# A change to a kernel

A Trainium2 kernel in raw Bass. Each change is traced through the code before it is run; then its result is given, and at the end why.

## The inputs

From the reference program:

~~~python
kernel_name = 'mk_gnn_preln_d2_gnn_r8_870605'
_drawn_inputs = setup_inputs
def setup_inputs(seed: int=0):
    np.random.seed(seed)
    _w = jnp.asarray
    def _rec_inputs():
        import jax
        import jax.numpy as jnp
        _gk = jax.random.key(seed)
        x = -0.0003019 + 1 * jax.random.normal(jax.random.fold_in(_gk, 1), (2500, 1024), jnp.float32)
        src = jax.random.randint(jax.random.fold_in(_gk, 2), (80000,), 0, 2500, jnp.int32)
        dst = jnp.minimum((2500 * jax.random.uniform(jax.random.fold_in(_gk, 3), (80000,)) ** 2.0).astype(jnp.int32), 19999)
        _o = jnp.argsort(dst, stable=True)
        src = src[_o]
        dst = dst[_o]
        edge_weight = jax.random.uniform(jax.random.fold_in(_gk, 13), (80000,), jnp.float32, 0.0, 0.999998)
        return (x, src, dst, edge_weight)
    x, src, dst, edge_weight = _rec_inputs()
    def _L0_gnn_setup():
        import jax, jax.numpy as jnp
        import numpy as np
        N_NODES = 2500
        N_EDGES = 40000
        F_IN = 1024
        F_OUT = 1024
        key = jax.random.key(seed)
        k1, k2, k3, k4, k5 = jax.random.split(key, 5)
        x = jax.random.normal(k1, (N_NODES, F_IN), dtype=jnp.float32)
        std = 1.0 / np.sqrt(F_OUT)
        W = jax.random.uniform(k2, (F_IN, F_OUT), minval=-std, maxval=std, dtype=jnp.float32)
        edge_w = jax.random.uniform(k3, (N_EDGES,), dtype=jnp.float32)
        src = jax.random.randint(k4, (N_EDGES,), 0, N_NODES, dtype=jnp.int32)
        dst = jax.random.randint(k5, (N_EDGES,), 0, N_NODES, dtype=jnp.int32)
        return {'x': x, 'W': W, 'edge_w': edge_w, 'src': src, 'dst': dst}
    _L0_gnn_all = _L0_gnn_setup()
    _L0_gnn_in = {k: v for k, v in _L0_gnn_all.items() if k in ('W',)}
    del _L0_gnn_all
    def _L1_gnn_setup():
        import jax, jax.numpy as jnp
        import numpy as np
        N = 2500
        E = 40000
        D_IN = 1024
        D_OUT = 1024
        key = jax.random.key(seed)
        k1, k2, k3, k4 = jax.random.split(key, 4)
        x = jax.random.normal(k1, (N, D_IN), dtype=jnp.float32)
        edge_index = jax.random.randint(k2, (2, E), 0, N, dtype=jnp.int64)
        W = jax.random.normal(k3, (D_OUT, D_IN), dtype=jnp.float32) * (1.0 / np.sqrt(D_IN))
        b = jax.random.normal(k4, (D_OUT,), dtype=jnp.float32) * 0.01
        return {'x': x, 'edge_index': edge_index, 'W': W, 'b': b}
    _L1_gnn_all = _L1_gnn_setup()
    _L1_gnn_in = {k: v for k, v in _L1_gnn_all.items() if k in ('W', 'b')}
    del _L1_gnn_all
    return {'x': x, 'src': src, 'dst': dst, 'edge_weight': edge_weight, 'L0_gnn_W': _L0_gnn_in['W'], 'L1_gnn_W': _L1_gnn_in['W'], 'L1_gnn_b': _L1_gnn_in['b']}
def setup_inputs(seed=0):
    import zlib
    import numpy as np
    out = dict(_drawn_inputs(seed))
    spreads = {}
    factors = {'L1_gnn_b': 37.236}
    for name, (base, spread) in spreads.items():
        noise = np.random.default_rng([zlib.crc32(name.encode()), seed]).standard_normal(out[name].shape)
        drawn = base * np.exp(spread * noise) if base else spread * noise
        out[name] = jnp.asarray(drawn.astype(out[name].dtype))
    for name, factor in factors.items():
        out[name] = (out[name] * factor).astype(out[name].dtype)
    return out
~~~

## The kernel

This version passes the check below. Parts that the changes do not touch are left out, as marked.

~~~python
from contextlib import ExitStack
import concourse.bass as bass
from concourse import mybir
def gnn_two_layers(nc, x, src, dst, edge_weight, w0, w1, b1, out):
    f32, i32, f16 = mybir.dt.float32, mybir.dt.int32, mybir.dt.float16
    ALU = mybir.AluOpType
    ACT = mybir.ActivationFunctionType
    AX = mybir.AxisListType
    P = 128
    N, D = x.shape
    E = src.shape[0]
    T = -(-N // P)
# ... lines 13 to 18 left out
    QPT = 8
    NQ = T * QPT
    RQ = P // QPT
    PRE = 2
    PQ = PRE * QPT
    QB = 64
    VB = QPT * QB
# ... lines 26 to 33 left out
    KD = D // P
    H = D // 2
    F = 4
    FS = 2
    NCK, CW, RW, CP2 = 5, 500, 125, 512
    HJ, HK, LJ, LK = 5, 4, 2, 10
    BPC = CW // RW
# ... lines 41 to 44 left out
    C_DOWN = 0.5
# ... lines 46 to 48 left out
    assert E == NCH * P and NCH == EP * J and EP <= P and T % 4 == 0 and D == 2 * 512
    assert N == NCK * CW == T * RW and NW == VB + 4 * (NQ - QB)
    VA = QPT * PQ
# ... lines 52 to 55 left out
    x1_dram = nc.dram_tensor("x1_scratch", [P + N, D], f32, kind="Internal").ap()[P:P + N, :]
    w_dram = nc.dram_tensor("w_scratch", [2, D, D], f16, kind="Internal").ap()
    c_dram = nc.dram_tensor("c_scratch", [2, T * P, T * P], f16, kind="Internal").ap()
    a_dram = nc.dram_tensor("a_scratch", [2, PQ, P, SW], f16, kind="Internal").ap()
    deg_dram = nc.dram_tensor("deg_scratch", [T, P], f32, kind="Internal").ap()
    ctx = ExitStack()
    with ctx:
# ... lines 63 to 66 left out
        h = sb("h", [P, T, D], f32)
        wmat = sb("wmat", [P, 2, KD, D], f16)
# ... lines 69 to 72 left out
        aux = sb("aux", [P, 6 * D], f16)
# ... lines 74 to 76 left out
        xt = sb("xt", [P, 2, D], f32)
# ... lines 78 to 85 left out
        deg = sb("deg", [P, 2 * T], f32)
        dinv = sb("dinv", [P, 2 * T], f32)
        dinv_s = sb("dinv_s", [P, T], f32)
        dinv_u = sb("dinv_u", [P, T], f32)
# ... lines 90 to 95 left out
        own_w = sb("own_w", [P, 2, NT], f16)
        chunk_no = sb("chunk_no", [P, J + 1], f32)
        WIN, AGG, TP, WO = [ctx.enter_context(nc.psum_tensor(f"pair{i}", [P, 1024], f32)) for i in range(4)]
        agg_s = aux[:, 0:2 * D].rearrange("p (q d) -> p q d", q=2)
        agg_t = aux[:, 2 * D:4 * D].rearrange("p (q k d) -> p q k d", q=2, k=KD)
        wstage = aux[:, 4 * D:6 * D].rearrange("p (a q f) -> p a q f", a=2, q=2)
        bank = [WIN[:, 0:512], WIN[:, 512:1024]]
        s_tot = scale
        def hpart(t, q):
            return h[:, t, q * H:(q + 1) * H].bitcast(f16)
        def wts(b):
            return area[:, b * T * P:(b + 1) * T * P].bitcast(f16).rearrange("p (q d k) -> p q d k", q=2, k=T)
        STG = 2 * T * P
        def quad_of(b, q):
            return wts(b).rearrange("p z d k -> p z (d k)")[:, :, q * SW:(q + 1) * SW]
        def c_stage(s):
            return area[:, STG + s * SW:STG + (s + 1) * SW]
        PARK = STG + 2 * SW
        parked = area[:, PARK:PARK + SW].bitcast(f16).rearrange("p (z x) -> p z x", z=2)
        early_second = area[:, PARK + SW:PARK + 3 * SW // 2].bitcast(f16)
        def second_of(s):
            a = STG + 4 * SW + s * SW // 2
            return area[:, a:a + SW // 2].bitcast(f16)
        c_parts = area[:, PARK + 3 * SW // 2:PARK + 5 * SW // 2].bitcast(f16).rearrange("p (z k d) -> p z k d", z=2, k=T)
        QH = 4
        CST = 4
        def c_half(b):
            return aux[:, b * 2 * T * QH * RQ:(b + 1) * 2 * T * QH * RQ].rearrange("p (z k d) -> p z k d", z=2, k=T)
        neg_early = area[:, PARK + 5 * SW // 2:PARK + 5 * SW // 2 + VA // 2].bitcast(f16)
        def by_source(a):
# ... lines 126 to 133 stand in the diff
            return area[:, 0:2 * KD * CW // 2].bitcast(f16).rearrange("p (f q s) -> p f q s", f=KD, q=2)[:, f, q]
        bias_b = area[:, KD * CW:KD * CW + D]
        s_acc = own_w[:].rearrange("p a t -> p (a t)").bitcast(f32)[:, 0:CW]
        w_nat = h[:, T - KD:T, :]
        def hs(t):
            return agg_s if t % 2 == 0 else xt[:, 0, :].bitcast(f16).rearrange("p (q d) -> p q d", q=2)
        def h_t(t):
            return agg_t if t % 2 == 0 else xt[:, 1, :].bitcast(f16).rearrange("p (q k d) -> p q k d", q=2, k=KD)
        def h2_tmp(t):
            return (area[:, 0:D], area[:, D:2 * D],
                    aux[:, 0:2 * D].bitcast(f32), aux[:, 2 * D:4 * D].bitcast(f32))[t % 4]
        def rows_of(n):
            return 2 if n < QB else 4
        def hot(s, r):
            cs = P + 3 * r * T
            return slots[:, s * SS:s * SS + 8 * cs].rearrange("p (t c) -> p t c", c=cs)
        hot_b = slots[:, 2 * SS:2 * SS + GS].rearrange("p (t c) -> p t c", c=CS)
        def twice(a, shape):
            return a.unsqueeze(len(shape) - 1).to_broadcast(shape)
        def win(pair, w, r):
            return pair[:, w * 64 * r:w * 64 * r + 3 * r * T]
        def sums_in(pair, r, f):
            return pair[:].rearrange("p (w x) -> p w x", x=64 * r)[:, :, f * r * T:(f + 1) * r * T]
        def by_window(a, r):
            return a.rearrange("p (w x) -> p w x", x=r * T)
        CP = T * P // F
        etab_c = etab[:, 0:CP * F].rearrange("p (c f) -> p c f", f=F)
        def nat(n, dt=f32):
            a = area[0:EP, n * J * P:(n + 1) * J * P]
            return a.bitcast(dt) if dt != f32 else a
# ... lines 164 to 266 left out
        c_out = [sem(f"c_out{s}") for s in range(2)]
        a_in = [sem(f"a_in{s}") for s in range(2)]
        deg_ready = sem("deg_ready")
        deg_out = sem("deg_out")
        degu_in = sem("degu_in")
        degu_ready = sem("degu_ready")
        dinv2_ready = sem("dinv2_ready")
# ... lines 274 to 285 left out
        x1_in = [sem(f"x1_in{g}") for g in range(6)]
# ... lines 287 to 303 left out
        def sums_of(c, f):
            pair, half = ((WIN, TP, AGG, WO)[f // 2], f % 2) if c == 0 else ((AGG, 0), (AGG, 1), (TP, 0))[f % 3]
            return pair[:, half * H:half * H + CW]
# ... lines 307 to 317 left out
        PRE_STEPS = steps_before(PQ)
        assert PRE_STEPS % 2 == 0 and all(len(touches_of(n)) % 8 == 0 for n in range(PQ))
        def steps_used(n):
            return steps_before(n) if isinstance(n, int) and n < PQ else n + PRE_STEPS - PQ
# ... lines 322 to 329 left out
        def windows_of(n, r):
            return n * QPT if r == 2 else n * 4 + VB - 4 * QB
# ... lines 332 to 336 left out
        PAST = NQ // 2 + QB // 2 + PRE_STEPS - PQ
# ... lines 338 to 354 left out
        ROW_AT, HOTS_AT, SELECT_AT, TABLE_AT = 5, 6, 9, 16
        OWN_AT = {7: (0, 0), 8: (0, 1), 10: (1, 0), 11: (1, 1), 12: (2, 0), 13: (2, 1), 14: (3, 0), 15: (3, 1)}
        SCRATCH_AT = sorted([ROW_AT, SELECT_AT, *OWN_AT])
        def scratch_uses(t):
            return sum(at < t for at in SCRATCH_AT)
# ... lines 360 to 363 left out
        def _(sp):
# ... lines 365 to 393 left out
            c_rows = [c_dram[z].rearrange("(k p) d -> p k d", p=P) for z in range(2)]
# ... lines 395 to 398 left out
            def park_counts(n):
                sp.wait_ge(c_lo, n + 1)
                for z in range(2):
                    sp.dma_start(c_rows[z][:, :, n * RQ:(n + 1) * RQ], c_parts[:, z]).then_inc(c_out[0], 16)
# ... lines 403 to 407 left out
            def store_counts(td, b):
                at = sp.snap(td * P + b * QH * RQ) if not isinstance(td, int) else td * P + b * QH * RQ
                sp.wait_ge(c_lo, QPT * td + QH * (b + 1))
                for z in range(2):
                    sp.dma_start(c_rows[z][:, :, bass.ds(at, QH * RQ)],
                                 c_half(b)[:, z]).then_inc(c_out[b], 16)
            for w in range(PQ):
# ... lines 415 to 432 left out
            sp.wait_ge(sup_out, T)
            sp.dma_start(xt[:, 0, :], x[0:P, :]).then_inc(xt_in[0], 16)
            park_quad(PQ - 1)
            park_counts(PQ - 1)
            fetch_parked(1)
            for k in range(2):
                sp.wait_ge(w_out[k], 16 * KD)
            def load_w1(f, q):
                at = bass.ds(f * P, P)
                sp.dma_start_transpose(wmat[:, q, :, at], w_dram[q, at, :]).then_inc(w1_in, 16)
            def store_x1(i, e, rows_n=P):
                td = 2 * i + e
                sp.wait_ge(x1_ready, td + 1 + X1_FROM)
                sp.dma_start(x1_dram[bass.ds(td * P, rows_n), :], xt[0:rows_n, e, :]).then_inc(x1_out[e], 16)
            def load_rows_of_next(i, e, rows_n=P, before=True):
                td = 2 * i + e
                if before:
                    sp.wait_ge(stats_ready, td)
                    sp.wait_ge(x1_out[1 - e], 16 * (i + e))
                sp.dma_start(xt[0:rows_n, 1 - e, :],
                             x[P:N, :][bass.ds(td * P, rows_n), :]).then_inc(xt_in[1 - e], 16)
            def first_layer(i, e, before=True, quads=True, rows_n=P):
                td = 2 * i + e
                if quads:
                    store_counts(td + 1, 0)
                if before:
                    store_x1(i - 1 + e, 1 - e)
                load_rows_of_next(i, e, rows_n, before=before)
                if quads:
# ... lines 462 to 468 stand in the diff
                    ctlo_in[j], 16)
            def load_x1(g):
                t0, n = X1_GROUPS[g]
                sp.dma_start(h[:, t0:t0 + n, :],
                             x1_dram[t0 * P:(t0 + n) * P, :].rearrange("(t p) d -> p t d", p=P)).then_inc(x1_in[g], 16)
            first_layer(0, 0, before=False, quads=False)
            first_layer(0, 1)
            first_layer(1, 0)
            last = T // 2 - 1
            with sp.Fori(1, last - 1) as j:
                first_layer(j, 1)
                load_w1(j - 1, 0)
                first_layer(j + 1, 0)
                load_w1(j - 1, 1)
            first_layer(last - 1, 1)
            load_w1(last - 2, 0)
            first_layer(last, 0, rows_n=LAST)
            load_w1(last - 2, 1)
# ... lines 487 to 492 stand in the diff
            sp.dma_start(deg_dram.rearrange("t p -> p t"), deg[:, 0:T], allow_slow_non_contiguous=True).then_inc(deg_out, 16)
            sp.wait_ge(win_lo, NQ)
            sp.wait_ge(c_out[0], 32 * (PQ + T - PRE))
            sp.wait_ge(c_out[1], 32 * (T - PRE))
            for s in range(2):
                sp.wait_ge(x1_out[s], 16 * last)
# ... lines 499 to 505 stand in the diff
                    sp.dma_start(deg[0:RW, T:2 * T], flat[0:N].rearrange("(t p) -> p t", p=RW),
                                 allow_slow_non_contiguous=True).then_inc(degu_in, 16)
            sp.wait_ge(agg_ready, T)
            sp.wait_ge(x1_out[0], 16 * (T // 2))
            load_x1(4)
            store_x1(last, 1, LAST)
            load_first_parts(0, HJ - 1)
            sp.wait_ge(x1_out[1], 16 * (T // 2))
            sp.dma_start(h[0:LAST, T - 1, :], x1_dram[(T - 1) * P:N, :]).then_inc(x1_in[5], 16)
            for j in range(LJ):
                load_second_parts(0, j)
            sp.dma_start(bias_b, b1.rearrange("(a n) -> a n", a=1).to_broadcast([P, D])).then_inc(b_in, 16)
            ROW_PARTS = ((0, RW // 16 * 16), (RW // 16 * 16, RW))
            def load_rows(m):
                e = m % 2
                need(sp, y_out[e], 32 * (m // 2))
                for a, b in ROW_PARTS:
                    sp.dma_start(xt[a:b, e, :], x1_dram[m * RW + a:m * RW + b, :]).then_inc(xr_in[e], 16)
            def store_last():
                m, e = T - 1, (T - 1) % 2
                for k in range(2):
                    sp.wait_ge(y_ready, m + k + 1)
                    for a, b in ROW_PARTS:
                        sp.dma_start(out[m * RW + a:m * RW + b, k * H:(k + 1) * H],
                                     xt[a:b, e, k * H:(k + 1) * H]).then_inc(y_out[e], 16)
            def store_tile(m):
                e = m % 2
                sp.wait_ge(y_ready, m + 1)
                for a, b in ROW_PARTS:
                    sp.dma_start(out[m * RW + a:m * RW + b, :], xt[a:b, e, :]).then_inc(y_out[e], 16)
# ... lines 536 to 538 left out
            for c in range(NCK):
                for b in range(BPC):
                    m = BPC * c + b
                    if c + 1 < NCK and b == 0:
                        sp.wait_ge(agg2_ready, KD * (c + 1))
                        sp.wait_ge(acc_ready, c + 1)
                        for j in range(HJ):
                            load_first_parts(c + 1, j)
# ... lines 547 to 558 left out
        def _(pool):
# ... lines 560 to 584 left out
            falls = [(n * QPT + w + 1, chunks_of(n, w)) for n in range(PQ) for w in range(QPT)]
# ... lines 586 to 594 left out
            pool.memset(deg[:], 1.0).then_inc(const_done, 1)
# ... lines 596 to 615 left out
            pool.tensor_scalar(half_ident, ident[:], C_DOWN, None, ALU.mult).then_inc(more_consts, 1)
# ... lines 617 to 632 left out
            def own_step(k, s, of=None):
                pool.wait_ge(hots_ready, k - 1)
                at = bass.ds(((k if of is None else of) - PRE_STEPS) * 8, 8)
                pool.tensor_copy(fbuf[:, s, 0:2], twice(own_k[:, :, at], [P, 2, 8, 2])).then_inc(own_fields, 1)
                pool.tensor_copy(fbuf[:, s, 2:4], twice(own_w[:, :, at], [P, 2, 8, 2])).then_inc(own_fields, 1)
# ... lines 638 to 643 left out
                pool.tensor_tensor(second_parts, by_source(c_stage(s)), first_parts, ALU.subtract).then_inc(c_lo, 1)
            def counts_of(n, td, q, first=False):
                sum_counts(n, q % CST)
                if not first:
                    last_left(n - 1, (q - 1) % QPT)
            def last_left(n, q):
                at = slice(q % QH * RQ, (q % QH + 1) * RQ)
                half = c_half(q // QH)
                counts_left(n, q % CST, half[:, 0, :, at], half[:, 1, :, at])
            def early_sum(n):
                sum_counts(n, n % 2)
            def early_left(n):
                counts_left(n, n % 2, c_parts[:, 0], c_parts[:, 1])
            pool.wait_ge(more_consts, 3)
            fields_of(0)
            for t in range(STEP0, T):
                w = t - STEP0
                if w < PQ:
                    if w > 0:
                        early_sum(w - 1)
                    if w + 1 < PQ:
                        fields_of(w + 1)
                    else:
                        pool.wait_ge(own_ready, len(OWN_AT))
                        own_step(PRE_STEPS, 0)
                    if w > 0:
                        early_left(w - 1)
                if t == max(W1_AT):
                    pool.wait_ge(wlo_ready, 2 * KD)
# ... lines 673 to 685 stand in the diff
                own_tile(td, 2)
            with pool.Fori(QB // QPT, T - 1) as td:
# ... lines 688 to 696 stand in the diff
        def _(dve):
            steps = [0]
            def chain(ins):
                steps[0] += 1
                ins.then_inc(dve_step, 1)
                dve.wait_ge(dve_step, steps[0])
            def moments(g):
                t0, n = X_GROUPS[g]
                dve.wait_ge(x_in[g], 16)
                if t0 + n == T:
                    dve.wait_ge(x_in[g + 1], 16)
                for t in range(t0, t0 + n):
                    for k in range(2):
                        last = nc.vector.bn_stats(stats[:, t, 6 * k:6 * k + 6], h[:, t, k * H:(k + 1) * H])
                chain(last)
                for t in range(t0, t0 + n):
                    last = nc.vector.bn_aggr(mv[:, t, :], stats[:, t, :])
                chain(last)
                at = slice(t0, t0 + n)
                nc.vector.tensor_scalar(scale[:, at], mv[:, at, 1], EPS, None, ALU.add).then_inc(var_ready, 1)
            def scale_shift(g):
                t0, n = X_GROUPS[g]
                dve.wait_ge(std_ready, g + 1)
                at = slice(t0, t0 + n)
                chain(nc.vector.reciprocal(scale[:, at], scale[:, at]))
                chain(nc.vector.tensor_scalar(scale[:, at], scale[:, at], H_UP, None, ALU.mult))
                nc.vector.scalar_tensor_tensor(shift[:, at], mv[:, at, 0], -1.0, scale[:, at],
                                               ALU.mult, ALU.mult).then_inc(norm_ready, 1)
            dve.sem_inc(x1_ready, X1_FROM)
# ... lines 726 to 755 left out
            unscale = sc[:, 16:18]
# ... lines 757 to 769 left out
            chain(nc.vector.tensor_scalar(unscale[:, 0:1], low[:, 2:3], wscale[:, 3:4], 1.0 / SUP_UP, ALU.mult, ALU.mult))
# ... lines 771 to 827 left out
            def steps_by_quad(a, b, cum, spare):
                n = b - a
                for v0, v1, per, n0 in ((a, min(b, VB), QPT, a // QPT), (max(a, VB), b, 4, QB)):
# ... lines 831 to 878 left out
            def own_hots(k, s, used, r):
                dve.wait_ge(own_fields, 2 * (k - PRE_STEPS) + 2)
                one_hots(k, s, used, r)
            def further(n, r):
# ... lines 883 to 886 left out
                with dve.If(some > 0):
# ... lines 888 to 894 left out
                    else:
                        with dve.Fori(0, per) as w:
                            further_of(dve.snap(v0 + w, min_val=0, max_val=NW - 1),
                                       chunks_of(n) if isinstance(n, int) and n < PQ else 0)
# ... lines 899 to 946 left out
            def residual(i, e):
# ... lines 948 to 950 left out
                for k in range(2):
                    ins = nc.vector.scalar_tensor_tensor(xt[:, e, k * H:(k + 1) * H], sum_pair(e)[:, k * H:(k + 1) * H],
                                                         unscale[:, 0:1], xt[:, e, k * H:(k + 1) * H],
# ... lines 954 to 962 left out
            def tile(i, e, r, after=None, first=False):
                td = 2 * i + e
                after = after or r
                for q in range(QPT):
                    n = QPT * (td + 1) + q
                    if q > 0:
                        if r == 2:
                            own_hots(n + PRE_STEPS - PQ, q % 2, n - 1 + PRE_STEPS - PQ, 2)
                        elif q % 2 == 1 and q < QPT - 1:
                            own_hots(n // 2 + 1 + QB // 2 + PRE_STEPS - PQ if isinstance(n, int) else
                                     (QPT // 2) * (td + 1) + (q + 1) // 2 + QB // 2 + PRE_STEPS - PQ,
# ... lines 974 to 982 left out
                own_hots(n + PRE_STEPS - PQ if r == 2 else (QPT // 2) * (td + 2) + QB // 2 + PRE_STEPS - PQ, 0,
                         n - 1 + PRE_STEPS - PQ if r == 2 else steps_used(n - 2), after)
# ... lines 985 to 1007 left out
            def select_windows():
                dve.wait_ge(own_copied, scratch_uses(SELECT_AT) + 1)
# ... lines 1010 to 1016 left out
            def table_share(t):
                if t in OWN_AT:
                    own_select(t)
                if t == SELECT_AT:
# ... lines 1021 to 1033 left out
            for w in range(PQ):
# ... lines 1035 to 1045 left out
                if w + 1 < PQ:
# ... lines 1047 to 1051 left out
            own_hots(PRE_STEPS, 0, PRE_STEPS - 1, 2)
            for t in range(PQ + STEP0 - 1, T):
                sup_left(t)
            def deg_turned():
                dve.wait_ge(win_sum, NQ)
                chain(nc.vector.tensor_reduce(deg[:, 0:T], by_source(deg_acc[:]), AX.X, ALU.add))
                chain(nc.vector.tensor_scalar(deg[:, 0:T], deg[:, 0:T], 1.0 / C_DOWN, None, ALU.mult))
                dve.sem_inc(deg_ready, 1)
                nc.vector.tensor_copy(dinv[:, 0:T], deg[:, 0:T])
                nc.vector.tensor_reduce(top[:, 0:1], deg[:, 0:T], AX.X, ALU.max).then_inc(top_ready, 1)
            with dve.Fori(0, QB // QPT // 2 - 2) as j:
                tile(j, 1, 2)
                tile(j + 1, 0, 2)
            j = QB // QPT // 2 - 2
# ... lines 1066 to 1079 left out
            def scales(t0, t1):
                chain(nc.vector.reciprocal(scale[:, t0:t1], scale[:, t0:t1]))
                chain(nc.vector.scalar_tensor_tensor(scale[:, t0:t1], scale[:, t0:t1], H_UP, dinv[:, t0:t1], ALU.mult, ALU.mult))
                nc.vector.scalar_tensor_tensor(shift[:, t0:t1], mv[:, t0:t1, 0], -1.0, scale[:, t0:t1],
                                               ALU.mult, ALU.mult).then_inc(norm_ready, 1)
            def split(t):
                dve.wait_ge(relu2_ready, t + 1)
                if t % 3 == 0:
                    dve.wait_ge(hi2_ready, t // 3 + 1)
                else:
                    chain(nc.vector.tensor_copy(hpart(t, 0), h2_tmp(t)))
                nc.vector.tensor_tensor(hpart(t, 1), h2_tmp(t), hpart(t, 0), ALU.subtract).then_inc(h2_ready, 1)
            dve.wait_ge(stats_ready, T - 1)
            variances(0, T - 1)
            dve.wait_ge(std_ready, NG + 2)
            chain(nc.vector.reciprocal(dinv[:, 0:T], dinv[:, 0:T]))
            scales(0, T - 1)
            dve.wait_ge(top_tp, 4)
            nc.vector.tensor_reduce(top[0:1, 2:3].bitcast(i32), bank[0][0:1, 0:P], AX.X, ALU.max).then_inc(top_row, 1)
            nc.vector.tensor_reduce(top[0:1, 8:9], bank[0][0:1, 0:P], AX.X, ALU.max).then_inc(top_row, 1)
            split(0)
            split(1)
            dve.wait_ge(top_all, 4)
            powers(bank[1][:, 0:1], 3, 1)
            nc.vector.tensor_scalar(scale_of[:, 3:4], sc[:, 11:12], 0.5, None, ALU.mult)
            chain(nc.vector.tensor_scalar(unscale[:, 1:2], low[:, 3:4], low[:, 0:1], 2.0 ** -14 / (C_DOWN * H_UP),
                                          ALU.mult, ALU.mult))
            dve.sem_inc(w_pow, 1)
            split(2)
            split(3)
            residual(last, 1)
            moments_of_x1(last, 1)
            for t in range(4, 7):
                split(t)
            dve.wait_ge(stats_ready, T)
            variances(T - 1, T)
            for t in range(7, T):
                split(t)
                if t == 8:
                    dve.wait_ge(degu_in, 16)
                    nc.vector.tensor_copy(dinv[:, T:2 * T], deg[:, T:2 * T]).then_inc(degu_ready, 1)
                if t == 11:
                    dve.wait_ge(std_ready, NG + 3)
                    scales(T - 1, T)
                if t == 14:
                    dve.wait_ge(dinv2_ready, 1)
                    chain(nc.vector.reciprocal(dinv[:, T:2 * T], dinv[:, T:2 * T]))
                    nc.vector.tensor_scalar(dinv_s[:], dinv[:, T:2 * T], 1.0 / C_DOWN, None, ALU.mult)
                    chain(nc.vector.tensor_scalar(dinv_u[:], dinv[:, T:2 * T], unscale[:, 1:2], None, ALU.mult))
            def sums2_left(c, f):
                dve.wait_ge(aggs2_ready, KD * c + f + 1)
                nc.vector.scalar_tensor_tensor(agg_of(f, 1), sums_of(c, f), scale_of[:, 3:4], agg_of(f, 0),
                                               ALU.mult, ALU.subtract).then_inc(aggs2_lo, 1)
            accs = [0]
            def norms(c, k0, k1, parts=(ct_hi_of, ct_lo_of)):
                for k in range(k0, k1):
                    if k % HK == 0 and ct_hi_of in parts:
                        dve.wait_ge(cthi_in[k // HK], 16 * (c + 1))
                    if k % LK == 0 and ct_lo_of in parts:
                        dve.wait_ge(ctlo_in[k // LK], 16 * (c + 1))
                    for part_of in parts:
                        counts = part_of(k)
                        if accs[0] > 0:
                            dve.wait_ge(acc_step, accs[0])
                        accs[0] += 1
                        if k == 0 and part_of is ct_hi_of:
                            ins = nc.vector.tensor_scalar(s_acc, counts, dinv[:, 0:1], None, ALU.mult)
                        else:
                            ins = nc.vector.scalar_tensor_tensor(s_acc, counts, dinv[:, k:k + 1], s_acc,
                                                                 ALU.mult, ALU.add)
                        ins.then_inc(acc_step, 1)
                if k1 == T and ct_lo_of in parts:
                    dve.wait_ge(acc_step, accs[0])
                    dve.sem_inc(acc_ready, 1)
            def finish(m):
                e = m % 2
                if m % BPC == 0:
                    dve.wait_ge(s_summed, m // BPC + 1)
                    nc.vector.tensor_tensor(s_tot[0:RW, m:m + BPC], TP[0:RW, H + m:H + m + BPC], dinv_s[0:RW, m:m + BPC],
                                            ALU.mult).then_inc(s_ready, 1)
                    dve.wait_ge(s_ready, m // BPC + 1)
                dve.wait_ge(xr_in[e], 32 * (m // 2 + 1))
                nc.vector.scalar_tensor_tensor(xt[0:RW, e, :], bias_b[0:RW, :], s_tot[0:RW, m:m + 1], xt[0:RW, e, :],
                                               ALU.mult, ALU.add).then_inc(x1b_ready, 1)
                dve.wait_ge(x1b_ready, m + 1)
                for k in range(2):
                    if k == 0 or m == T - 1:
                        dve.wait_ge(wout2_ready, m + k + 1)
                    ins = nc.vector.scalar_tensor_tensor(xt[0:RW, e, k * H:(k + 1) * H],
                                                         out_pair(m)[0:RW, k * H:(k + 1) * H],
                                                         dinv_u[0:RW, m:m + 1], xt[0:RW, e, k * H:(k + 1) * H],
                                                         ALU.mult, ALU.add)
                    if k == 1 or m == T - 1:
                        ins.then_inc(y_ready, 1)
            norms(0, 0, T, (ct_hi_of,))
            for c in range(NCK):
                step = T // KD + 1
                for f in range(KD):
                    sums2_left(c, f)
                    if c == 0:
                        norms(c, f, f + 1, (ct_lo_of,))
                    elif step * f < T:
                        norms(c, min(T, step * f), min(T, step * (f + 1)))
                if c == 0:
                    norms(c, KD, T, (ct_lo_of,))
                    dve.wait_ge(b_in, 16)
                for b in range(BPC):
                    finish(BPC * c + b)
        @block.scalar
        def _(act):
            def window_out(n, s, r, freed, to, seconds, pair):
                through = act.value_load(quad_tab[0:1, bass.ds(n * 2 + 1, 1)], min_val=1, max_val=MOST + 1)
                need(act, c_lo, n + 1 - freed)
                need(act, win_lo, n - 1)
                act.wait_ge(step_used, steps_used(n + 1))
                act.wait_ge(further_used, through)
                act.activation(by_window(c_stage(s), r), sums_in(pair, r, 0), ACT.Copy, scale=C_DOWN)
                act.activation(by_window(to, r), sums_in(pair, r, 1), ACT.Copy, scale=A_DOWN)
                act.activation(by_window(seconds, r), sums_in(pair, r, 2), ACT.Copy, scale=A_DOWN).then_inc(win_act, 1)
            def counts_first(n, s, to):
                act.wait_ge(c_self, n + 1)
                act.activation(to, by_source(c_stage(s)), ACT.Copy).then_inc(c_hi, 1)
            def early_counts_first(n):
                need(act, c_out[0], 32 * n)
                counts_first(n, n % 2, c_parts[:, 0])
            def early_window_out(n):
                need(act, a_out, 32 * n)
                window_out(n, n % 2, 2, 2, parked[:, 0], early_second, WIN)
            def tile(td, e, r, before=True):
                for q in range(QPT):
# ... lines 1210 to 1213 left out
                    if q > 0 or before:
                        p = (q - 1) % QPT
                        b = p // QH
                        if p % QH == 0:
                            act.wait_ge(c_out[b], (32 * PQ if b == 0 else 0) + 32 * (td + 1 - PRE))
# ... lines 1219 to 1223 left out
            def std(g):
                t0, n = X_GROUPS[g]
                act.wait_ge(var_ready, g + 1)
                act.activation(scale[:, t0:t0 + n], scale[:, t0:t0 + n], ACT.Sqrt).then_inc(std_ready, 1)
# ... lines 1228 to 1290 left out
            for t in range(T):
# ... lines 1292 to 1317 left out
                if t in SCRATCH_AT:
                    tables_out(t)
                w = t - STEP0
                if 0 <= w < PQ:
# ... lines 1322 to 1327 left out
            early_counts_first(PQ - 1)
            act.wait_ge(table_ready, 2)
            act.wait_ge(c_lo, PQ)
            act.wait_ge(a_out, 32 * PQ)
            act.wait_ge(c_out[0], 32 * PQ)
            for k in range(2):
                act.wait_ge(w_out[k], 16 * KD)
            tile(1, 1, 2, before=False)
            tile(2, 0, 2)
            with act.Fori(1, QB // QPT // 2 - 1) as j:
                tile(2 * j + 1, 1, 2)
                tile(2 * j + 2, 0, 2)
            with act.Fori(QB // QPT // 2 - 1, T // 2 - 1) as j:
                tile(2 * j + 1, 1, 4)
                tile(2 * j + 2, 0, 4)
            counts_first(NQ - 1, CST - 1, c_half(1)[:, 0, :, (QH - 1) * RQ:QH * RQ])
            act.wait_ge(var_ready, NG + 1)
            for a in (scale, dinv):
                a = a[:, 0:T - 1] if a is scale else a[:, 0:T]
                act.activation(a, a, ACT.Sqrt).then_inc(std_ready, 1)
            act.wait_ge(norm_ready, NG + 1)
            for t in range(T):
                if t % 4 == 0 or t == T - 1:
                    act.wait_ge(x1_in[t // 4 if t < T - 1 else 5], 16)
                if t == 11:
                    act.wait_ge(var_ready, NG + 2)
                    act.activation(scale[:, T - 1:T], scale[:, T - 1:T], ACT.Sqrt).then_inc(std_ready, 1)
                if t == T - 1:
                    act.wait_ge(norm_ready, NG + 2)
                need(act, h2_ready, t - 3)
                act.activation(h2_tmp(t), h[:, t, :], ACT.Relu, bias=shift[:, t:t + 1],
                               scale=scale[:, t:t + 1]).then_inc(relu2_ready, 1)
                if t % 3 == 0:
                    act.wait_ge(relu2_ready, t + 1)
                    act.activation(hpart(t, 0), h2_tmp(t), ACT.Copy).then_inc(hi2_ready, 1)
                if t == 12:
                    act.wait_ge(degu_ready, 1)
                    act.activation(dinv[:, T:2 * T], dinv[:, T:2 * T], ACT.Sqrt).then_inc(dinv2_ready, 1)
            act.wait_ge(w_pow, 3)
            for c in range(NCK):
                for f in range(KD):
                    act.wait_ge(agg2_ready, KD * c + f + 1)
                    act.activation(agg_of(f, 0), sums_of(c, f), ACT.Copy, scale=sc[:, 15:16]).then_inc(aggs2_ready, 1)
        @block.tensor
        def _(pe):
            pe.wait_ge(const_done, CONSTS)
            def spread_max(n, count, col=0, row=bank[0]):
                pe.wait_ge(top_ready, n + 1)
                pe.transpose(row[0:1, 0:count], top[0:count, col:col + 1], ident[0:count, 0:count]).then_inc(top_tp, 1)
            def to_all(rows_done, dest, a, b):
                pe.wait_ge(top_row, rows_done)
                pe.matmul(dest, ones[0:1, :], top[0:1, a:b], start=True, stop=True).then_inc(top_all, 1)
            spread_max(0, EP)
            def turn_field(f):
                if f in (0, 2):
                    pe.wait_ge(fields_ready, 1 + f // 2)
                if f == 3:
                    pe.wait_ge(etab_ready, 2)
                for j in range(J):
                    last = pe.transpose(field_bank(f)[:, j * P:j * P + EP], field[f][:, j * P:(j + 1) * P],
                                        ident[0:EP, 0:EP])
                last.then_inc(field_tp, 1)
            def spread_scans(k):
                pe.wait_ge(scans_ready, 2)
                if k == 0:
                    pe.wait_ge(etab_ready, 3)
                else:
                    pe.wait_ge(below_ready, 1)
                for a, n in ((0, 512), (512, NCH - 512)):
                    last = pe.matmul(WIN[:, a:a + n], ones[0:1, :], scans[:, k * NCH + a:k * NCH + a + n],
                                     start=True, stop=True)
# ... lines 1399 to 1438 left out
            def own_step(k, s, r, pair, half=0):
                pe.wait_ge(hots_ready, k + 1)
                for w in range(16 // r):
                    last = multiply(hot(s, r), half * 4 + w, win(pair, w, r), first=w % (8 // r) == 0)
                last.then_inc(step_used, 1)
            def tables(t):
# ... lines 1445 to 1454 left out
                if t == SELECT_AT:
# ... lines 1456 to 1504 left out
            def dense(i, e, g, slots_at=SUMS_AT):
# ... lines 1506 to 1508 left out
                if g == 0:
                    if isinstance(td, int) and td < PRE:
# ... lines 1511 to 1522 left out
            def tile(i, e, row_n):
                for g in range(QPT):
                    n = QPT * (2 * i + e + 1) + g
                    pair = win_pair(g % 2)
                    pe.wait_ge(win_evac, n - 1)
                    if row_n == 2:
                        own_step(n + PRE_STEPS - PQ, g % 2, 2, pair)
                    else:
                        own_step((2 * i + e + 1) * 4 + g // 2 + QB // 2 + PRE_STEPS - PQ, g // 2 % 2, 4, pair, g % 2)
                    dense(i, e, g, SUMS_EARLY)
                    further(n, row_n, pair)
            transpose_rows(0)
            to_all(1, bank[1][:, 0:1], 1, 2)
            turn_field(0)
            turn_field(1)
            spread_max(1, P, 4)
            to_all(2, bank[1][:, 0:1], 7, 8)
            pe.wait_ge(etab_ready, 1)
            pe.wait_ge(w_pow, 1)
            turn_field(2)
            STEPS_AT = {2: (3, 5), 3: (3, 4, 6), 4: (2, 3, 5, 7), 8: (2, 3, 4, 5, 6, 7, 7, 7)}
            for t in range(T):
                w = t - STEP0
                quad = 0 <= w < PQ
                support(t, 0, 2)
                if w == 0:
                    to_all(3, bank[1][:, 0:1], 5, 6)
                if t + 1 < T:
                    transpose_rows(t + 1)
                for k in range(2, KD):
                    support(t, k, k + 1)
                    if t == 0 and k == 2:
# ... lines 1555 to 1561 stand in the diff
                        pe.wait_ge(table_ready, 1)
                        pe.wait_ge(w_pow, 2)
                    if quad:
                        all_steps = steps_of(w)
                        for i, at in enumerate(STEPS_AT[len(all_steps)]):
                            if at == k:
# ... lines 1568 to 1574 stand in the diff
            pe.wait_ge(win_evac, PQ)
            pe.wait_ge(table_ready, 2)
            for g in range(QPT):
                dense(0, 0, g)
            pe.wait_ge(a_in[1], 32)
            last_pair = QB // QPT // 2 - 1
            with pe.Fori(0, last_pair) as i:
                tile(i, 1, 2)
                tile(i + 1, 0, 2)
            with pe.Fori(last_pair, T // 2 - 1) as i:
                tile(i, 1, 4)
                tile(i + 1, 0, 4)
            i = T // 2 - 1
            for g in range(QPT):
                dense(i, 1, g)
                if g == 4:
                    spread_max(3, P)
                if g == 6:
                    to_all(5, bank[1][:, 0:1], 8, 9)
            most_reg = pe.alloc_register("most_edges")
            pe.load(most_reg, top[0:1, 2:3].bitcast(i32))
            most = pe.snap(most_reg, min_val=0, max_val=E + 1)
            def by_counts(c, f, k, counts, first=False, last=False):
                for q in range(2):
                    ins = pe.matmul(sums_of(c, f), hpart(k, q)[:, f * P:(f + 1) * P], counts, start=first and q == 0,
                                    stop=last and q == 1, skip_group_check=True)
                return ins
            def second_halves(c, fs):
                if 0 in fs:
                    for j in range(LJ):
# ... lines 1605 to 1609 left out
            def sums_of_first():
                for fs in ((2, 3, 4, 5), (0, 1, 6, 7)):
                    for k in range(4):
                        pe.wait_ge(cthi_in[k // HK], 16)
# ... lines 1614 to 1619 left out
                for k in range(4, T - 4):
                    pe.wait_ge(cthi_in[k // HK], 16)
# ... lines 1622 to 1631 left out
            def sums(c):
                for f in range(KD):
                    need(pe, aggs2_lo, KD * c + f - 2)
                    for k in range(T):
                        if f == k % HK == 0:
                            pe.wait_ge(cthi_in[k // HK], 16 * (c + 1))
# ... lines 1638 to 1688 left out
~~~

## The check

Each version is built for the chip and then run in the instruction-level simulator with its race detector on. The run must end, and the outputs must be finite and agree with the reference within bounds. A version can fail by a data race, a semaphore race, a deadlock, NaN or inf, wrong values, a read of memory that it has not written, or a refusal by the build. The simulator fills memory that was never written with NaN and refuses most reads of bytes that still belong to an earlier tile.

## Change 1, to the kernel above

~~~diff
--- before.py
+++ after.py
@@ -126,8 +126,9 @@
             return a.rearrange("p (d k) -> p k d", k=T)
         ct_hi = area[:, STG:STG + T * CP2 // 2].bitcast(f16).rearrange("p (k n) -> p k n", k=T)
         ct_lo = [a[:, 0:LK * CP2].rearrange("p (k n) -> p k n", k=LK) for a in (etab[:].bitcast(f16), slots[:])]
+        ct_first = aux[:, 4 * D:6 * D].rearrange("p (k n) -> p k n", k=HK)
         def ct_hi_of(k):
-            return ct_hi[:, k, 0:CW]
+            return ct_first[:, k, 0:CW] if k < HK else ct_hi[:, k, 0:CW]
         def ct_lo_of(k):
             return ct_lo[k // LK][:, k % LK, 0:CW]
         def agg_of(f, q):
@@ -462,7 +463,7 @@
                     store_counts(td + 1, 1)
             def load_first_parts(c, j):
                 at = slice(HK * j, HK * (j + 1))
-                sp.dma_start_transpose(ct_hi[:, at, :], c_dram[0, c * CW:c * CW + CP2, HK * j * P:HK * (j + 1) * P]).then_inc(
+                sp.dma_start_transpose(ct_hi[:, at, :] if j else ct_first, c_dram[0, c * CW:c * CW + CP2, HK * j * P:HK * (j + 1) * P]).then_inc(
                     cthi_in[j], 16)
             def load_second_parts(c, j):
                 sp.dma_start_transpose(ct_lo[j], c_dram[1, c * CW:c * CW + CP2, LK * j * P:LK * (j + 1) * P]).then_inc(
@@ -487,6 +488,9 @@
             for f in range(last - 1, KD):
                 for z in range(2):
                     load_w1(f, z)
+            sp.wait_ge(c_out[0], 32 * (PQ + HK - PRE))
+            sp.wait_ge(c_out[1], 32 * (HK - PRE))
+            load_first_parts(0, 0)
             sp.wait_ge(agg_ready, T - 1)
             store_x1(last, 0)
             sp.wait_ge(deg_ready, 1)
@@ -499,7 +503,9 @@
             for k in range(4):
                 sp.wait_ge(sup_free, k + 1)
                 load_x1(k)
-                load_first_parts(0, k)
+                if k > 0:
+                    sp.wait_ge(x1_in[k - 1], 16)
+                    load_first_parts(0, k)
                 if k == 1:
                     sp.wait_ge(deg_out, 16)
                     flat = deg_dram.rearrange("t p -> (t p)")
@@ -673,13 +679,14 @@
                     pool.memset(h[:, T - 1, :], 0.0).then_inc(pad_done, 1)
             early_sum(PQ - 1)
             early_left(PQ - 1)
+            own_step(PRE_STEPS + 1, 1)
             def own_tile(td, r, first=False):
                 for q in range(QPT):
                     n = QPT * td + q
                     if r == 2:
-                        own_step(n + 1 + PRE_STEPS - PQ, (q + 1) % 2)
+                        own_step(n + 2 + PRE_STEPS - PQ, q % 2)
                     elif q % 2 == 0:
-                        own_step((QPT // 2) * td + q // 2 + 1 + QB // 2 + PRE_STEPS - PQ, (q // 2 + 1) % 2)
+                        own_step((QPT // 2) * td + q // 2 + 2 + QB // 2 + PRE_STEPS - PQ, q // 2 % 2)
                     counts_of(n, td, q, first=first and q == 0)
             own_tile(PRE, 2, first=True)
             with pool.Fori(PRE + 1, QB // QPT) as td:
@@ -688,9 +695,9 @@
                 own_tile(td, 4)
             td = T - 1
             for q in range(QPT):
-                if q % 2 == 0:
-                    own_step((QPT // 2) * td + q // 2 + 1 + QB // 2 + PRE_STEPS - PQ, (q // 2 + 1) % 2,
-                             of=PRE_STEPS if q == QPT - 2 else None)
+                if q % 2 == 0 and q < QPT - 2:
+                    own_step((QPT // 2) * td + q // 2 + 2 + QB // 2 + PRE_STEPS - PQ, q // 2 % 2,
+                             of=PRE_STEPS if q == QPT - 4 else None)
                 counts_of(QPT * td + q, td, q)
             last_left(NQ - 1, QPT - 1)
         @block.vector
@@ -1555,7 +1562,7 @@
                         turn_field(3)
                     if t < 2 and k == KD - 1:
                         spread_scans(t)
-                    if w == -1 and k == 5:
+                    if w == -1 and k == 6:
                         pe.wait_ge(ranges_ready, 2)
                         spread_max(2, P, 3)
                     if w == 0 and k == 2:
@@ -1568,7 +1575,7 @@
                                 if i == 0:
                                     need(pe, win_evac, w)
                                 step(w, all_steps[i], all_steps[i][0] % 2, WIN)
-                    if k == 5 and t in SCRATCH_AT:
+                    if k == (7 if t == SELECT_AT else 5) and t in SCRATCH_AT:
                         tables(t)
                 if quad:
                     further(w, 2, WIN)
~~~

### Trace

1. The diff, in order:
 - `ct_first = aux[:, 4D:6D]` is a new f16 view, and `ct_hi_of(k)` uses it for k < 4.
 - `load_first_parts(c, 0)` writes `ct_first`, still incrementing `cthi_in[0]`.
 - SP gains two `c_out` waits and an early `load_first_parts(0, 0)`.
 - The k loop skips `load_first_parts(0, 0)` and waits on `x1_in[k - 1]` before the other parts.
 - Pool issues `own_step(PRE_STEPS + 1, 1)` early, and each later `own_step` runs one step further ahead (`fbuf`, `own_fields`, `hots_ready`).
 - The `own_step` calls of the Pool tail for td = 19 end at q = 4.
 - PE moves `spread_max(2, P, 3)` from k 5 to k 6, and `tables(SELECT_AT)` from k 5 to k 7.

2. Shape of `ct_first`. D = 1024, so the view is aux elements 4096 to 6144, which is 2048 f16. HK * CP2 = 4 * 512 = 2048. The transposing DMA reads a 512 x 512 f16 block: 2-byte elements, partition dimension a multiple of 16, SBUF destination, issued from SP. The Trainium skill's page on DMA allows that form. The view fits.

3. Is the DRAM source of the early load complete? `load_first_parts(0, 0)` reads `c_dram[0, 0:512, 0:512]`. Columns 0 to 511 belong to tiles 0 to 3. Tiles 0 and 1 come from `park_counts` (PQ = 16 quads of RQ = 16 columns, 32 increments each on `c_out[0]`). Tiles 2 and 3 come from `store_counts`, with 32 on each of `c_out[0]` and `c_out[1]`. The waits are 32 * 18 = 576 and 32 * 2 = 64. Can later stores fill those counts early? ACT waits `c_out[b]` to 32 * (td + 1 - PRE), plus 32 * PQ for b = 0, before it refills a half, and SP waits `c_lo` before storing it. Each store of one half therefore begins only after the previous one has landed. The two thresholds are sound for the source columns.

4. Who else uses the destination bytes? `wstage` is the same range, but the SP program has already waited `w_out[k]` to 16 * KD, so its outgoing copies have landed. `agg_t` and `agg_s` end at 4096. `c_half(b)` is `aux[:, b*2*T*QH*RQ:(b+1)*2*T*QH*RQ]`. With T = 20 (NCK * CW = 2500 = 20 * 125), QH = 4 and RQ = 128 / 8 = 16, one half has 2 * 20 * 4 * 16 = 2560 elements. `c_half(0)` is 0 to 2560 and `c_half(1)` is 2560 to 5120. Its z = 1 part is 3840 to 5120. The new view overlaps it in elements 4096 to 5120, which is z = 1, k = 4 to 19.

5. Is every use of `c_half(1)` over by the early load? last = T // 2 - 1 = 9.
 - First trip of the tile stores: `first_layer(0, 1)` has td = 1 and stores tile 2.
 - Middle trip: `first_layer(4, 1)` has td = 9 and stores tile 10.
 - Last: `first_layer(9, 0)` has td = 18. It calls `store_counts(19, 0)`, then `store_x1`, then `load_rows_of_next`, then `store_counts(19, 1)`.
 That final call waits `c_lo` for 8 * 19 + 4 * 2 = 160 and issues two DMAs that read `c_half(1)`, incrementing `c_out[1]`. The writers on Pool and ACT are complete by then, because SP's `c_lo` wait covers them. The open question is the two DMA reads.

6. What stands between those reads and the new write? `load_w1(7, 1)` follows with no wait. The loop `range(last - 1, KD)` is `range(8, 8)` and empty. Then come `c_out[0]` at 576 and `c_out[1]` at 64. Before tile 19's half 1 is issued, the stores of tiles 2 to 18 have landed, so `c_out[1]` is already 32 * 17 = 544. The wait for 64 passes immediately. Completion of tile 19's store is 32 * 18 = 576 on `c_out[1]`, and it is awaited only later, in `sp.wait_ge(c_out[1], 32 * (T - PRE))`, after the early load has been issued.

7. Could the shared SP queue order them? The Trainium skill's DMA page states that descriptors on one queue are pipelined, that nothing orders DMAs across the 16 engines, and that the ordering an author has is the completion semaphore. The store reads all 128 partitions of `c_half(1)`, while the transposing DMA writes all 128 partitions of `ct_first`, through different descriptor splits. Neither `load_w1(7, 1)` nor any semaphore forms a link. This is an unordered read of SBUF against a write to the same bytes. In the version before the change, the first parts went into `area` after both full `c_out` waits.

8. The k loop. `load_x1(k - 1)` was issued by SP itself in the preceding trip and adds 16 to `x1_in[k - 1]`, so the wait for k = 1, 2, 3 can be met. It cannot hang.

9. Pool one step ahead: does slot reuse hold? `own_step(k, s)` waits `hots_ready` to k - 1, so hots of k - 2, the last user of that slot, are done. The new first call has k = PRE_STEPS + 1 in slot 1, and PRE_STEPS is even. At n = 16 the k is PRE_STEPS + 2, slot 0. At n = 63 it is 65 + PRE_STEPS - PQ, slot 1. At td = 8, q = 0, the r = 4 form gives 66 + PRE_STEPS - PQ, slot 0, so the sequence continues. In td = 19 the q = 0, 2, 4 calls give 110, 111, 112 (same offset), and 112 uses `of=PRE_STEPS`. The old code ended at 112 too.

10. Can the new distance deadlock? At n the call needs the hots of n, and `counts_of(n)` needs that window's product anyway. DVE waits `own_fields` to 2 * (k - PRE_STEPS) + 2, already supplied for k = n one call earlier. No cycle shows in the printed waits.

11. The PE moves stay within the same t. `spread_max(2, P, 3)` writes `bank[0]` in WIN before `support(t, 7, 8)` rather than `support(t, 6, 7)`. The bodies of `tables` and `support` are left out, so the printed lines show no fault there.

12. Later chunks: `load_first_parts(c + 1, 0)` follows `agg2_ready` and `acc_ready`, which cover the PE and DVE reads of `ct_first`. `h2_tmp` stops at aux element 4096, so it does not meet the view.

13. The fault met first is that of steps 5 to 7: the early transposing DMA writes aux 4096 to 5120 while tile 19's store of `c_half(1)` may still be reading it, on every schedule without an ordering semaphore. The race detector is expected to report it. Remaining doubt lies only in whether the detector treats two DMAs on the SP queue as ordered.

Verdict before the run: it fails with a data race (chance of passing: 10 in 100).

### Result

The version failed with a data race.

~~~text
RaceCondition: Single-core race (core 0)
WRITE(aux) without proper synchronization with prior op READ(aux) that updates c_out1 to 576, but this WRITE only waited on c_out1 >= 544. Both are SDMA packets (numbered per (queue, engine) ring, over the whole run, in the order their producers registered them): prior is packets on HWDGE queue of SP (qSPDynamicHW) engines 0,1,2,3,4,5,6,7,8,9,10,11,12,13,14,15 (#237 on engine 0); current is packets on HWDGE queue of SP (qSPDynamicHW) engines 0,1,2,3,4,5,6,7,8,9,10,11,12,13,14,15 (#239 on engine 0): the two DMAs spray these bytes over their engines differently (or the simulator does not know wh [cut]
Prior Instruction I-409 :  SP DMACopy out=[dt.float16@c_scratch_set+6556096:[[2560, 128], [327680, 20], [1, 64]]] in=[dt.float16@aux_set+3840:[[6144, 128], [64, 20], [1, 64]]] queue=qSPDynamicHW mode=Copy oob_is_err=True cce_op=AluOpType.bypass single_packet=False ant_dge_precooked=True  update:S[c_out1]+=16
Current Instruction I-413 :  SP DmaTransposeAnt wait:S[c_out1]>=64 out=[dt.float16@aux_set+4096:[[6144, 128], [512, 4], [1, 512]]] in=[dt.float16@c_scratch_set:[[2560, 512], [1, 512]]] tile_src_rows=16 tile_src_cols=128  update:S[cthi_in0]+=16
~~~

## Trying a fix

Steps 5 to 7 found this fault. The prior read is tile 19's z = 1 store from aux+3840, which brings c_out1 to 576. I-413 writes from aux+4096 after waiting for 64, with only 544 guaranteed. The wait must cover 32 * (T - PRE) = 576; c_out[0] needs nothing more, since c_half(0) ends at 2560.

~~~diff
--- before.py
+++ after.py
@@ -490,5 +490,5 @@
                     load_w1(f, z)
             sp.wait_ge(c_out[0], 32 * (PQ + HK - PRE))
-            sp.wait_ge(c_out[1], 32 * (HK - PRE))
+            sp.wait_ge(c_out[1], 32 * (T - PRE))
             load_first_parts(0, 0)
             sp.wait_ge(agg_ready, T - 1)
~~~

All 18 stores of c_half(1) add 32 each, so a count of 576 means that every read of it has landed before ct_first is written. The stores are already issued and need nothing later from SP, so the wait can be met. The early load still precedes the agg_ready wait. The remaining risk is a second fault in the final phase, which the stopped run never reached; the printed readers of ct_first show none. Chance of passing: 86 in 100.

The patched version passed the check.

The run confirms that awaiting the last stores of `c_half(1)` removes the race, and that no second fault shows in the simulator; the patched version was not run on a chip. The patch cures the fault. It gives up the overlap of the early load with tile 19's second-half store, and SP issues nothing after that wait until the store has landed. By the same rule, placing the early load below the later `sp.wait_ge(c_out[1], 32 * (T - PRE))` would also remove this race, but it would put the load behind the `agg_ready` wait again; it was not run. No run tested the other hunks alone.

## Why change 1 failed

The new waits cover the DRAM source, not the destination. Before the change the first parts went into `ct_hi`, in `area`, behind both full `c_out` waits, and that load never touched `aux`.

The deciding rule is on the Trainium skill's DMA page: nothing orders DMAs across the 16 engines, and the completion semaphore is what orders two DMAs. Read-before-write order holds only within one queue of one engine. A chip can thus store wrong second parts for tile 19; not run.

The trace in hindsight. The forecast was right, and by the right cause. Steps 4 to 7 decided it, and they hold.

Step 10 is false in "already supplied for k = n one call earlier": `own_step(n + 2 + PRE_STEPS - PQ, ...)` at n means that the fields for n's own step came two calls earlier.

The result settles step 13's doubt: the detector does not take these two DMAs on SP's queue as ordered. The patched version keeps the Pool run-ahead of steps 9 and 10 and the PE moves of step 11, and it passed with them. That answers their open doubts for this check, although step 11 rested on left-out bodies of `tables` and `support`.

To carry over. When a DMA load is moved earlier into a reused buffer, check its waits twice: once for the source's writers and once for every access, by an engine or by a DMA, that may still use the destination bytes. An earlier DMA from the same issuing queue counts too, because a later DMA is not ordered behind it across engines.
